# A change to a kernel

A Trainium2 kernel in raw Bass. Each change is traced through the code before it is run; then its result is given, and at the end why.

## The inputs

From the reference program:

~~~python
kernel_name = 'mk_xattn_ffn_d4_seqx_r8_a5e7b9'
~~~

The reference program's inputs, by name, type and shape:

~~~text
x: float32 [4, 256, 256]
ctx_512: float32 [4, 256, 64]
L0_xattn_W_k: float32 [64, 64]
L0_xattn_b_k: float32 [64]
L0_xattn_ln_gamma: float32 [256]
L0_xattn_ln_beta: float32 [256]
L0_ffn_router_weight: float32 [16, 256]
L0_ffn_w_gate: float32 [16, 176, 256]
L0_ffn_w_up: float32 [16, 176, 256]
L0_ffn_w_down: float32 [16, 256, 176]
L0_ffn_ws_gate: float32 [704, 256]
L0_ffn_ws_up: float32 [704, 256]
L0_ffn_ws_down: float32 [256, 704]
L0_ffn_w_shared_gate: float32 [1, 256]
L1_xattn_Wq: float32 [2048, 256]
L1_xattn_w_kc_q: float32 [16, 128, 192]
L1_xattn_w_kc_kv: float32 [16, 128, 64]
L1_xattn_W_qr: float32 [16, 192, 64]
L1_xattn_W_kr: float32 [16, 64, 64]
L1_xattn_Wo: float32 [256, 2048]
L1_ffn_w_gate: float32 [1024, 256]
L1_ffn_w_up: float32 [1024, 256]
L1_ffn_w_down: float32 [256, 1024]
L2_xattn_Wq: float32 [64, 64]
L2_xattn_Wk: float32 [64, 64]
L2_xattn_gamma_raw: float32 []
L2_ffn_router_w: float32 [8, 256]
L2_ffn_down_w: float32 [8, 16, 256]
L2_ffn_up_w: float32 [8, 256, 16]
L3_xattn_Wq: float32 [2048, 256]
L3_xattn_w_kc_q: float32 [16, 128, 192]
L3_xattn_w_kc_kv: float32 [16, 128, 64]
L3_xattn_W_qr: float32 [16, 192, 64]
L3_xattn_W_kr: float32 [16, 64, 64]
L3_xattn_Wo: float32 [256, 2048]
L3_ffn_router_w: float32 [16, 256]
L3_ffn_w_gate: float32 [16, 256, 176]
L3_ffn_w_up: float32 [16, 256, 176]
L3_ffn_w_down: float32 [16, 176, 256]
L3_ffn_sh_gate: float32 [256, 704]
L3_ffn_sh_up: float32 [256, 704]
L3_ffn_sh_down: float32 [704, 256]
L3_ffn_sh_gate_w: float32 [256, 1]
~~~

## The kernel

This version passes the check below. Parts that the changes do not touch are left out, as marked.

~~~python
from contextlib import ExitStack
import numpy as np
import concourse.bass as bass
from concourse import mybir
F32 = mybir.dt.float32
F32R = mybir.dt.float32r
BF16 = mybir.dt.bfloat16
U16 = mybir.dt.uint16
U32 = mybir.dt.uint32
ALU = mybir.AluOpType
ACT = mybir.ActivationFunctionType
AX = mybir.AxisListType
P = 128
B, S, D, C = 4, 256, 256, 64
T = B * S // P
TOK = B * S
KD = D // P
H, HK, CQ, R = 16, 128, 192, 64
CH = CQ // 2
E, FE, FS = 16, 176, 704
EX = E + 1
FT = (E * FE + FS + P - 1) // P
GRP = 2
NG = FT // GRP
LOOP = NG // 2
HALF = TOK // 2
TOPK = 4
I1 = 1024
KEEP = int(S * 0.3)
E2, IE2 = 8, 16
RNE = 1.5 * 2.0 ** 23
BIG = 3.0e38
class Chain:
    def __init__(self, eng, sem):
        self.eng, self.sem, self.base, self.at, self.trip = eng, sem, 0, 0, 0
    def __call__(self, ins):
        ins.then_inc(self.sem, 1)
        self.at += 1
        self.eng.wait_ge(self.sem, self.trip + self.base + self.at)
    def enter(self, i, first, per):
        self.base, self.at, self.first, self.per = self.base + self.at - first * per, 0, first, per
        self.trip = i * per
    def leave(self, trips):
        assert self.at == self.per, (self.at, self.per)
        self.base, self.at, self.trip = self.base + (self.first + trips) * self.per, 0, 0
def build(nc, a, out, stages=8):
    ctx = ExitStack()
    with ctx:
        def sb(name, shape, dt=F32):
            return ctx.enter_context(nc.sbuf_tensor(name, shape, dt))
        sems = {}
        def sem(name):
            if name not in sems:
                sems[name] = ctx.enter_context(nc.semaphore(name))
            return sems[name]
        PB = [ctx.enter_context(nc.psum_tensor(f"bank{i}", [P, 512], F32)) for i in range(8)]
        X = sb("X", [P, T, D])
        XN = sb("XN", [P, T, D])
        XT = sb("XT", [P, KD, TOK])
        A = sb("A", [P, T, S])
        ident = sb("ident", [P, P])
        identb = sb("identb", [P, P], BF16)
# ... lines 63 to 71 left out
        WB = sb("WB", [P, 3, 2048], BF16)
        WF = sb("WF", [P, 6144])
        RF = sb("RF", [P, 2048])
        PF = sb("PF", [P, 8, D])
        RAW = sb("RAW", [P, 2, 4352])
# ... lines 77 to 79 left out
        PH = sb("PH", [P, 10240])
        PR = sb("PR", [P, 9216], F32R)
        XTr = PR[:, 0:4096].rearrange("p (a k n) -> p a k n", a=2, k=KD)
# ... lines 83 to 93 left out
        SIM = PH[:, 8192:8192 + T * S].rearrange("p (t s) -> p t s", t=T)
# ... lines 95 to 106 left out
        SCT = PH[0:3 * EX, 5376:5888].bitcast(BF16)
        o = 5888
        pr = PH[:, o:o + T * EX].rearrange("p (t e) -> p t e", t=T); o += T * EX
        pm = PH[:, o:o + T * EX].rearrange("p (t e) -> p t e", t=T); o += T * EX
# ... lines 111 to 115 left out
        scp = PH[:, o:o + T * 3 * EX // 2].bitcast(BF16).rearrange("p (t c e) -> p t c e", t=T, c=3); o += T * 3 * EX // 2
# ... lines 117 to 121 left out
        PT = PH[:, 3072:4096].rearrange("p (q l s) -> p q l s", q=2, l=2)
        CC = PH[:, 4096:4608].rearrange("p (q s c) -> p q s c", q=2, s=2)
        CCT = PH[:, 4608:5120].rearrange("p (q s) -> p q s", q=2)
# ... lines 125 to 134 left out
        MF = WF[:, 0:2048].rearrange("p (k w) -> p k w", k=KD)
        GF = WF[:, 2048:3072].rearrange("p (h c) -> p h c", h=H)
# ... lines 137 to 145 left out
        XQ = PH[:, 0:1024].bitcast(BF16).rearrange("p (t d) -> p t d", t=T)
        XQT = PH[:, 1024:2048].bitcast(BF16).rearrange("p (k n) -> p k n", k=KD)
# ... lines 148 to 163 left out
        FUSED = (6, 5)
        def fused_bank(l, n):
            return PB[4 + n % 4] if l == 0 else PB[6 + n % 2]
# ... lines 167 to 180 left out
        FUSE_SHARE = [range(4 * FUSED[1] * t // T, 4 * FUSED[1] * (t + 1) // T) for t in range(T)]
        block = ctx.enter_context(nc.Block())
        FFN_AT = {1: 0, 7: 1}
# ... lines 184 to 196 left out
            def ffn_weights(f):
                w, sel = a[f"w{f}"], a["sel"]
                sp.wait_ge(sem("stage_done"), (1, 7)[f])
                for g in range(2):
                    sp.dma_start(ring[:, g, :], w[g]).then_inc(sem(f"w_full{g}"), 16)
                    sp.dma_start(selr[:, g, :].bitcast(U16), sel[:, g * 256:(g + 1) * 256]).then_inc(sem(f"sel_full{g}"), 16)
                with sp.Fori(1, LOOP) as i:
                    for g in range(2):
                        sp.wait_ge(sem("wd_low"), i * 4 + (4 * LOOP * f - 4 + 2 * (g + 1)))
                        sp.dma_start(ring[:, g, :], w[bass.ds(i * 2 + g, 1)].rearrange("g p w -> p (g w)")).then_inc(sem(f"w_full{g}"), 16)
                        sp.wait_ge(sem("spread_done"), i * 8 + (8 * LOOP * f - 8 + 4 * (g + 1)))
                        sp.dma_start(selr[:, g, :].bitcast(U16), sel[:, bass.ds(i * 512 + g * 256, 256)]).then_inc(sem(f"sel_full{g}"), 16)
            def attention_weights(l):
                for g in range(4):
                    if g >= 2:
                        sp.wait_ge(sem("fuse_done"), (0, 24)[l] + FUSED[l] * (g - 1))
                    for dst, name in ((rWq, "Wq"), (rWo, "Wo"), (rKv, "Kv"), (rKr, "Kr"), (rQr, "Qr")):
                        sp.dma_start(dst[:, g % 2], a[f"{name}{l}"][:, 4 * g:4 * g + 4, :]).then_inc(sem(f"raw_loaded{g % 2}"), 16)
                    if l == 0:
                        sp.dma_start(rKq[:, g % 2], a["Kq0"][:, 4 * g:4 * g + 4, :]).then_inc(sem(f"raw_loaded{g % 2}"), 16)
                    else:
                        sp.dma_start(rKqT[:, g % 2], a["Kq1"][:, :, 4 * g:4 * g + 4, :]).then_inc(sem(f"raw_loaded{g % 2}"), 16)
# ... lines 219 to 240 left out
        def _(pe):
            mm = nc.tensor.matmul
            def ln_transposes(k):
                for tg in range(2):
                    for kk in range(KD):
                        for q in range(4):
                            t = tg * 4 + q
                            pe.wait_ge(sem("ln_x"), 8 * k + t + 1)
                            last = nc.tensor.transpose(PB[tg * 2 + kk][:, q * P:(q + 1) * P],
                                                       XN[:, t, kk * P:(kk + 1) * P], ident[:, :])
                        last.then_inc(sem("ln_T"), 1)
                pe.wait_ge(sem("xt_act"), 2 * (k + 1))
                pe.wait_ge(sem("xt_dve"), 2 * (k + 1))
            def context():
                pe.wait_ge(sem("consts_loaded"), 16 * 11)
                pe.wait_ge(sem("ctx_ones"), 1)
                for n in range(2):
                    mm(PB[n][0:C, :], wkaug, ctxT[:, n * 512:(n + 1) * 512], start=True, stop=True).then_inc(sem("kvT_done"), 1)
                for t in range(T):
                    last = mm(PB[2][:, t * C:(t + 1) * C], ctxT[:, t * P:(t + 1) * P], wkaug, start=True, stop=True)
                last.then_inc(sem("kv_done"), 1)
                mm(PB[3][0:C, 0:C], wq2, wk2, start=True, stop=True).then_inc(sem("n2_done"), 1)
                pe.wait_ge(sem("n2_copied"), 1)
                for n in range(2):
                    mm(PB[4 + n][0:C, :], n2, ctxT[0:C, n * 512:(n + 1) * 512], start=True, stop=True).then_inc(sem("uT_done"), 1)
                pe.wait_ge(sem("kvr_ready"), 1)
                for n in range(2):
                    for q in range(4):
                        t = 4 * n + q
                        last = nc.tensor.transpose(PB[6 + n][:, q * P:(q + 1) * P],
                                                   kvdup[:, t, :, :].rearrange("p a c -> p (a c)"), ident[:, :])
                    last.then_inc(sem("kvrT_done"), 1)
# ... lines 273 to 275 left out
                for t in range(T):
                    b = t // 2
                    last = mm(PB[b][:, (t % 2) * S:(t % 2 + 1) * S], uT[:, t * P:(t + 1) * P], ctxT[0:C, b * S:(b + 1) * S],
                              start=True, stop=True)
                    if t % 2:
                        last.then_inc(sem("sim_done"), 1)
            def l0_attention():
                ln_transposes(0)
                pe.wait_ge(sem("kvrT_copied"), 2)
                for b in range(B):
                    for k in range(KD):
                        last = mm(PB[4 + b // 2][0:C, (b % 2) * S:(b % 2 + 1) * S], kv0[:, 2 * b + k, :],
                                  XT[:, k, b * S:(b + 1) * S], start=(k == 0), stop=(k == KD - 1))
                    if b % 2:
                        last.then_inc(sem("l0_out"), 1)
                pe.wait_ge(sem("l0_out_copied"), 2)
                for t in range(T):
                    b = t // 2
                    last = mm(PB[b][:, (t % 2) * S:(t % 2 + 1) * S], outT[:, t * P:(t + 1) * P], kvT0[:, b * S:(b + 1) * S],
                              start=True, stop=True)
                    if t % 2:
                        last.then_inc(sem("l0_sim"), 1)
            def ffn(f, lnk):
                ln_transposes(lnk)
                pe.wait_ge(sem("router_loaded"), 64)
                wr = wr01[:, f, :].rearrange("p (k e) -> p k e", k=KD)
                for t in range(T):
                    for k in range(KD):
                        last = mm(PB[0][:, t * EX:(t + 1) * EX], XT[:, k, t * P:(t + 1) * P], wr[:, k, :],
                                  start=(k == 0), stop=(k == KD - 1))
                last.then_inc(sem("logits"), 1)
                pe.wait_ge(sem("scores_split"), f + 1)
                scT = PB[1][:, :].bitcast(BF16)
                for t in range(T):
                    last = nc.tensor.transpose(scT[0:3 * EX, t * P:(t + 1) * P], scp[:, t, :, :].rearrange("p c e -> p (c e)"), identb[:, :])
                last.then_inc(sem("scoresT"), 1)
                pe.wait_ge(sem("scoresT_copied"), f + 1)
                base = f * 8 * LOOP
                HI_LO = ((0, 0), (0, 1), (1, 0))
                pe.wait_ge(sem("xtr_done"), 4 * (f + 1))
                def gate_up(i, u):
                    jj, half = u // 2 % 2, u % 2
                    n = i * 8 + (u + base)
                    if half == 0:
                        pe.wait_ge(sem("wg_high"), i * 4 + (u // 2 + 1 + base // 2))
                        pe.wait_ge(sem("wg_low"), i * 4 + (u // 2 + 1 + base // 2))
                    if not (isinstance(i, int) and i == 0 and u < 2):
                        pe.wait_ge(sem("h_done"), n - 1)
                    for dst, w, done in ((PB[u % 2], 0, "gate_done"), (PB[2 + u % 2], 256, "up_done")):
                        for k in range(KD):
                            for x, y in HI_LO:
                                last = mm(dst[:, :], WGr[:, x, jj, w + k * P:w + (k + 1) * P], XTr[:, y, k, half * HALF:(half + 1) * HALF],
                                          start=(k == 0 and x + y == 0), stop=(k == KD - 1 and x == 1))
                        last.then_inc(sem(done), 1)
                def spread(i, u):
                    g, jj, half = u // 4, u // 2 % 2, u % 2
                    if u % 4 == 0:
                        pe.wait_ge(sem(f"sel_full{g}"), i * 16 + (16 + 16 * LOOP * f))
                    pe.wait_ge(sem("silu_done"), i * 8 + (u + base + 1))
                    mm(PB[u % 2][:, :], selr[:, g, jj * P:(jj + 1) * P], SCT[:, half * HALF:(half + 1) * HALF],
                       start=True, stop=True).then_inc(sem("spread_done"), 1)
                def down(i, u, first=False):
                    jj, half = u // 2 % 2, u % 2
                    if half == 0:
                        pe.wait_ge(sem("wd_high"), i * 4 + (u // 2 + 1 + base // 2))
                        pe.wait_ge(sem("wd_low"), i * 4 + (u // 2 + 1 + base // 2))
                    pe.wait_ge(sem("h_low"), i * 8 + (u + base + 1))
                    for q in range(4):
                        for x, y in HI_LO:
                            last = mm(PB[4 + half * 2 + q // 2][:, (q % 2) * D:(q % 2 + 1) * D], HTr[:, x, u % 2, q * P:(q + 1) * P],
                                      WDr[:, y, jj, :], start=(first and q % 2 == 0 and x + y == 0), stop=False, skip_group_check=True)
                    last.then_inc(sem("down_done"), 1)
                def trip(i, first):
                    for u in range(8):
                        gate_up(i, u)
                        if not (first and u < 1):
                            spread(i if u else i - 1, (u - 1) % 8)
                        if not (first and u < 2):
                            down(i if u > 1 else i - 1, (u - 2) % 8, first=first and u - 2 < 2)
                trip(0, True)
                with pe.Fori(1, LOOP) as i:
                    trip(i, False)
                spread(LOOP - 1, 7)
                down(LOOP - 1, 6)
                down(LOOP - 1, 7)
            def fuse(l):
                for n in range(4 * FUSED[l]):
                    fuse_step(l, n)
                pe.wait_ge(sem("fuse_copied"), 24)
            def fuse_step(l, n):
                base = (0, 24)[l]
                g, part = divmod(n, FUSED[l])
                e = g % 2
                dst = fused_bank(l, n)
                ring = (4, 2)[l]
                if n >= ring:
                    pe.wait_ge(sem("fuse_copied"), base + n - ring + 1)
                if part == 0:
                    pe.wait_ge(sem(f"raw_loaded{g % 2}"), 96 * (2 * l + g // 2 + 1))
                    for q in range(4):
                        for half in range(2):
                            last = mm(dst[0:CH, (q * 2 + half) * C:(q * 2 + half + 1) * C], rQr[:, e, q, half * CH:(half + 1) * CH],
                                      rKr[:, e, q, :], start=True, stop=True)
                elif part == 1:
                    for q in range(4):
                        last = mm(dst[(q % 2) * C:(q % 2 + 1) * C, (q // 2) * D:(q // 2 + 1) * D], rKv[:, e, q, :], rWo[:, e, q, :],
                                  start=True, stop=True)
                elif l == 0:
                    k, q2 = divmod(part - 2, 2)
                    for q in range(2):
                        last = mm(dst[:, q * CQ:(q + 1) * CQ], rWq[:, e, 2 * q2 + q, k * P:(k + 1) * P], rKq[:, e, 2 * q2 + q, :],
                                  start=True, stop=True)
                elif part == 2:
                    pe.wait_ge(sem("fuse_copied"), base + 5 * g + 1)
                    for q in range(4):
                        for half in range(2):
                            last = mm(dst[:, q * C:(q + 1) * C], rKqT[:, e, half, q, :], RFv[:, 4 * g + q, half, :],
                                      start=(half == 0), stop=(half == 1))
                else:
                    pe.wait_ge(sem("fuse_copied"), base + 5 * g + 3)
                    k = part - 3
                    for q in range(4):
                        last = mm(dst[:, q * C:(q + 1) * C], rWq[:, e, q, k * P:(k + 1) * P], GF[:, 4 * g + q, :],
                                  start=True, stop=True)
                last.then_inc(sem("fuse_done"), 1)
            def attention(l, lnk):
                ln_transposes(lnk)
                def at(name, value):
                    if not isinstance(value, int) or value > 0:
                        pe.wait_ge(sem(name), value)
# ... lines 406 to 408 left out
                    def cols(m):
                        bb = b + m // H
                        return slice(bb * S, bb * S + S) if isinstance(b, int) else bass.ds(bb * S, S)
# ... lines 412 to 489 left out
            def quantized():
# ... lines 491 to 497 left out
                pe.wait_ge(sem("wq_ready"), 3)
                def gate_up(t):
                    if t:
                        pe.wait_ge(sem("q_silu"), t * 2)
                        pe.wait_ge(sem("q_h"), t * 2)
                    for m in range(2):
                        for c in range(2):
                            for k in range(KD):
                                last = mm(PB[2 * m + c][:, :], XQT[:, k, t * P:(t + 1) * P], WB[:, m, k * I1 + c * 512:k * I1 + c * 512 + 512],
                                          start=(k == 0), stop=(k == KD - 1))
                            last.then_inc(sem("q_gu"), 1)
                def down(t):
                    hT = PB[4][:, :].bitcast(BF16)
                    pe.wait_ge(sem("q_quant"), t + 1)
                    for c in range(8):
                        last = nc.tensor.transpose(hT[:, c * P:(c + 1) * P], hqb[:, c * P:(c + 1) * P], identb[:, :])
                    last.then_inc(sem("q_T"), 1)
                    pe.wait_ge(sem("q_Tcopied"), t + 1)
                    pe.wait_ge(sem("q_bank_free"), t + 1)
                    for c in range(8):
                        last = mm(PB[5][:, 0:D], hqT[:, c * P:(c + 1) * P], WB[:, 2, c * D:(c + 1) * D], start=(c == 0), stop=(c == 7))
                    last.then_inc(sem("q_down"), 1)
# ... lines 520 to 526 left out
                down(T - 1)
            def small_experts(lnk):
                ln_transposes(lnk)
                for t in range(T):
# ... lines 531 to 551 left out
            def adjacency():
                pe.wait_ge(sem("a_kept"), 1)
                for b in range(B):
                    for r in range(2):
                        for c in range(2):
                            last = nc.tensor.transpose(PB[b][:, r * S + c * P:r * S + (c + 1) * P], A[:, 2 * b + c, r * P:(r + 1) * P], ident[:, :])
                    last.then_inc(sem("aT_done"), 1)
# ... lines 559 to 577 left out
        def _(dve):
# ... lines 579 to 581 left out
            def done(ins):
                stage[0] += 1
                ins.then_inc(sem("stage_done"), 1)
                dve.wait_ge(sem("stage_done"), stage[0])
            def normalize(k, lnk):
                for t in range(T):
                    v.bn_stats(st6[:, t, :], X[:, t, :]).then_inc(sem("dve_stats"), 1)
                for t in range(T):
                    dve.wait_ge(sem("dve_stats"), 8 * k + t + 1)
                    last = v.bn_aggr(mv[:, t, :], st6[:, t, :])
                last.then_inc(sem("ln_stat"), 1)
                dve.wait_ge(sem("ln_std"), k + 1)
                link(v.reciprocal(rstd[:, :], rstd[:, :]))
                for t in range(T):
                    last = v.tensor_scalar(XN[:, t, :], X[:, t, :], mv[:, t, 0:1], rstd[:, t:t + 1], ALU.subtract, ALU.mult)
                    if lnk is not None:
                        last.then_inc(sem("ln_x"), 1)
                if lnk is None:
                    return link(last)
                for kk in range(KD):
                    dve.wait_ge(sem("ln_T"), 4 * lnk + 3 + kk)
                    v.tensor_copy(XT[:, kk, 512:1024], PB[2 + kk][:, :]).then_inc(sem("xt_dve"), 1)
            def context():
                v.memset(ones[:, :], 1.0).then_inc(sem("dve_chain"), 1); link.at += 1
# ... lines 606 to 630 left out
            def l0_attention():
# ... lines 632 to 642 left out
                for t in range(T):
                    last = v.tensor_scalar(XN[:, t, :], PB[t // 2][:, (t % 2) * S:(t % 2 + 1) * S], mv[:, t, 0:1],
                                           rstd[:, t:t + 1], ALU.subtract, ALU.mult)
                link(last)
                g8 = gam.unsqueeze(1).to_broadcast([P, T, D])
                b8 = bet.unsqueeze(1).to_broadcast([P, T, D])
                link(v.tensor_tensor(XN[:, :, :], XN[:, :, :], g8, ALU.mult))
                link(v.tensor_tensor(XN[:, :, :], XN[:, :, :], b8, ALU.add))
                link(v.tensor_reduce(sc8[:, 0, :], XN[:, :, :], AX.X, ALU.max))
                v.tensor_tensor(XN[:, :, :], XN[:, :, :], sc8[:, 0, :].unsqueeze(2).to_broadcast([P, T, D]), ALU.subtract)\
                    .then_inc(sem("l0_shift"), 1)
                dve.wait_ge(sem("l0_exp"), 1)
                link(v.tensor_reduce(sc8[:, 1, :], XN[:, :, :], AX.X, ALU.add))
                link(v.reciprocal(sc8[:, 2, :], sc8[:, 1, :]))
                for t in range(T):
                    last = v.scalar_tensor_tensor(X[:, t, :], XN[:, t, :], sc8[:, 2, t:t + 1], X[:, t, :], ALU.mult, ALU.add)
                done(last)
            def scores(f):
                lg = PB[0][:, 0:T * EX].rearrange("p (t e) -> p t e", t=T)
                over = lambda col: col.unsqueeze(2).to_broadcast([P, T, E])
                dve.wait_ge(sem("logits"), f + 1)
                link(v.tensor_reduce(sc8[:, 0, :], lg[:, :, 0:E], AX.X, ALU.max))
                v.tensor_tensor(pm[:, :, 0:E], lg[:, :, 0:E], over(sc8[:, 0, :]), ALU.subtract)
                v.tensor_scalar(pm[:, :, E:EX], lg[:, :, E:EX], -1.0, None, ALU.mult).then_inc(sem("logits_shifted"), 1)
                dve.wait_ge(sem("logits_exp"), f + 1)
                v.tensor_scalar(pm[:, :, E:EX], pr[:, :, E:EX], 1.0, None, ALU.add)
                link(v.tensor_reduce(sc8[:, 0, :], pr[:, :, 0:E], AX.X, ALU.add))
                link(v.reciprocal(sc8[:, 1, :], sc8[:, 0, :]))
                link(v.tensor_tensor(pk[:, :, :], pr[:, :, 0:E], over(sc8[:, 1, :]), ALU.mult))
                for t in range(T):
                    last = v.max(top8[:, t, :], pk[:, t, :])
                link(last)
                for t in range(T):
                    last = v.max_index(idx8[:, t, :], top8[:, t, :], pk[:, t, :])
                link(last)
                link(v.tensor_copy(idf[:, :, :], idx8[:, :, :]))
                dve.wait_ge(sem("router_loaded"), 64)
                io = iote[:, :].unsqueeze(1).to_broadcast([P, T, E])
                link(v.tensor_tensor(pm[:, :, 0:E], io, over(idf[:, :, 0]), ALU.is_equal))
                for c in range(1, TOPK):
                    link(v.tensor_tensor(pq[:, :, :], io, over(idf[:, :, c]), ALU.is_equal))
                    link(v.tensor_tensor(pm[:, :, 0:E], pm[:, :, 0:E], pq[:, :, :], ALU.add))
                link(v.tensor_tensor(pr[:, :, 0:E], pm[:, :, 0:E], pk[:, :, :], ALU.mult))
                if f == 1:
                    link(v.tensor_reduce(sc8[:, 0, :], pr[:, :, 0:E], AX.X, ALU.add))
                    link(v.tensor_scalar(sc8[:, 0, :], sc8[:, 0, :], 1e-9, None, ALU.max))
                    link(v.reciprocal(sc8[:, 1, :], sc8[:, 0, :]))
                    link(v.tensor_tensor(pr[:, :, 0:E], pr[:, :, 0:E], over(sc8[:, 1, :]), ALU.mult))
                link(v.reciprocal(pr[:, :, E:EX], pm[:, :, E:EX]))
                link(v.tensor_copy(scp[:, :, 0, :], pr))
                link(v.tensor_tensor(pr, pr, scp[:, :, 0, :], ALU.subtract))
                link(v.tensor_copy(scp[:, :, 1, :], pr))
                link(v.tensor_tensor(pr, pr, scp[:, :, 1, :], ALU.subtract))
                v.tensor_copy(scp[:, :, 2, :], pr).then_inc(sem("scores_split"), 1)
                dve.wait_ge(sem("scoresT"), f + 1)
                v.tensor_copy(SCT, PB[1][0:3 * EX, :].bitcast(BF16)).then_inc(sem("scoresT_copied"), 1)
            PER_TILE = 2 * ((KEEP - 1) // 8) + 3
            def keep_neighbours(t, u):
                row = bass.ds(t, 1) if not isinstance(t, int) else slice(t, t + 1)
                spacer = lambda: v.tensor_copy(small[:, 9:10], small[:, 0:1])
                rounds = (KEEP - 1) // 8
                if u == 0:
                    link(v.tensor_copy(twork.unsqueeze(1), SIM[:, row, :]))
                for _ in range(2 if u < rounds // 2 else rounds % 2 if u == rounds // 2 else 0):
                    spacer()
                    link(v.max(tmax, twork))
                    spacer()
                    link(v.match_replace(twork, tmax, twork, -BIG))
                if u == 7:
                    spacer()
                    link(v.max(tmax, twork))
                    last_kept = (KEEP - 1) % 8
                    link(v.scalar_tensor_tensor(A[:, row, :], SIM[:, row, :], tmax[:, last_kept:last_kept + 1], A[:, row, :],
                                                ALU.is_ge, ALU.mult))
            def ffn(f, stage, lnk):
                normalize(stage, lnk)
                scores(f)
                base = f * 8 * LOOP
                if f == 0:
                    dve.wait_ge(sem("sim_sigmoid"), 1)
                for kk in range(KD):
                    for tg in range(2):
                        dve.wait_ge(sem("xtr_high"), 4 * f + 2 * kk + tg + 1)
                        n5 = slice(tg * 512, tg * 512 + 512)
                        v.tensor_tensor(XTr[:, 1, kk, n5], XT[:, kk, n5], XTr[:, 0, kk, n5].bitcast(F32), ALU.subtract)\
                            .then_inc(sem("xtr_done"), 1)
                def low(n, u):
                    dve.wait_ge(sem("h_high"), n + 1)
                    v.tensor_tensor(HTr[:, 1, u % 2, :], tmu[:, u % 2, :], HTr[:, 0, u % 2, :].bitcast(F32), ALU.subtract)\
                        .then_inc(sem("h_low"), 1)
                def unit(i, u):
                    n = i * 8 + (u + base)
                    first = isinstance(i, int)
                    dve.wait_ge(sem("silu_done"), n + 1)
                    dve.wait_ge(sem("up_done"), n + 1)
                    v.tensor_tensor(tmu[:, u % 2, :], sil[:, u % 2, :], PB[2 + u % 2][:, :], ALU.mult).then_inc(sem("t_done"), 1)
                    dve.wait_ge(sem("t_done"), n + 1)
                    dve.wait_ge(sem("spread_done"), n + 1)
                    v.tensor_tensor(tmu[:, u % 2, :], tmu[:, u % 2, :], PB[u % 2][:, :], ALU.mult).then_inc(sem("h_done"), 1)
                    low(n, u)
                    if f == 0:
                        if first:
                            keep_neighbours(0, u)
                        else:
                            keep_neighbours(i, u)
                for u in range(8):
                    unit(0, u)
                with dve.Fori(1, LOOP) as i:
                    if f == 0:
                        link.enter(i, 1, PER_TILE)
                    for u in range(8):
                        unit(i, u)
                if f == 0:
                    link.leave(LOOP - 1)
                    for t in range(LOOP, T):
                        for u in range(8):
                            keep_neighbours(t, u)
                dve.wait_ge(sem("down_done"), 8 * LOOP * (f + 1))
                for q in range(4):
                    xs = X[:, 2 * q:2 * q + 2, :]
                    last = v.tensor_tensor(xs, xs, PB[4 + q][:, :].rearrange("p (s d) -> p s d", s=2), ALU.add)
                done(last)
            def attention(l, stage_, lnk):
                normalize(stage_, lnk)
                if l == 0:
                    dve.wait_ge(sem("rope_loaded"), 32)
                def at(name, value):
                    if not isinstance(value, int) or value > 0:
                        dve.wait_ge(sem(name), value)
                def step(b, h):
                    hb, pb = b * H + l * B * H, b * 8 + l * B * 8
                    inside = lambda m: not isinstance(b, int) or 0 <= b * H + m < B * H
                    m = h + 4
                    if l == 0 and inside(m):
# ... lines 777 to 811 left out
                for h in range(H + 5):
                    step(B - 1, h)
                    if l == 0 and stages >= 4 and 2 <= h < 11:
# ... lines 815 to 822 left out
                        else:
                            dve.wait_ge(sem("wq_part"), 2 * m + 2)
                            v.tensor_scalar(WB[:, m, :], w, RNE, None, ALU.subtract).then_inc(sem("wq_ready"), 1)
                dve.wait_ge(sem("y_added"), B * (l + 1))
                done(v.tensor_copy(small[:, 8:9], small[:, 0:1]))
            def quantized():
# ... lines 829 to 835 left out
                link(v.tensor_scalar(qt, qt, 127.0, RNE, ALU.min, ALU.add))
                v.tensor_scalar(XQ.rearrange("p t d -> p (t d)"), qt, RNE, None, ALU.subtract).then_inc(sem("xq_ready"), 1)
                dve.wait_ge(sem("w_scales"), 1)
                v.tensor_copy(hs[:, 0:1], amax[:, 0:1]).then_inc(sem("q_bank_free"), 1)
# ... lines 840 to 843 left out
                def col(ap, t):
                    return ap[:, t:t + 1] if isinstance(t, int) else ap[:, bass.ds(t, 1)]
                def hidden(t):
# ... lines 847 to 861 left out
                    if not isinstance(t, int):
                        dve.wait_ge(sem("q_T"), t)
                    v.tensor_scalar(hqb, hq, RNE, None, ALU.subtract).then_inc(sem("q_quant"), 1)
                def add(t, before):
                    dve.wait_ge(sem("q_down"), t + 1 - before)
                    xs = X[:, t:t + 1, :] if isinstance(t, int) else X[:, bass.ds(t - before, 1), :]
                    ysc = ys8[:, t:t + 1] if isinstance(t, int) else ys8[:, bass.ds(t - before, 1)]
                    last = v.scalar_tensor_tensor(xs, PB[5][:, 0:D].unsqueeze(1), ysc, xs, ALU.mult, ALU.add)
                    return last
# ... lines 871 to 877 left out
            def adjacency():
                normalize(4, None)
                v.tensor_scalar(small[:, 4:5], small[:, 3:4], -1.0, 1.0, ALU.mult, ALU.add)
                link(v.tensor_scalar(small[:, 5:6], small[:, 3:4], 0.5, None, ALU.mult))
                for b in range(B):
                    dve.wait_ge(sem("aT_done"), b + 1)
                    ab = A[:, 2 * b:2 * b + 2, :]
                    last = v.tensor_tensor(ab, ab, PB[b][:, :].rearrange("p (s l) -> p s l", s=2), ALU.add)
                link(last)
                link(v.scalar_tensor_tensor(X[:, :, :], XN[:, :, :], small[:, 4:5], X[:, :, :], ALU.mult, ALU.add))
                done(v.scalar_tensor_tensor(X[:, :, :], A[:, :, :], small[:, 5:6], X[:, :, :], ALU.mult, ALU.add))
            def small_experts(lnk):
                normalize(5, lnk)
                lg = PB[4][:, 0:T * E2].rearrange("p (t e) -> p t e", t=T)
# ... lines 892 to 894 left out
                link(v.tensor_reduce(sc8[:, 0, :], lg, AX.X, ALU.max))
                v.tensor_tensor(pm[:, :, e8], lg, over(sc8[:, 0, :]), ALU.subtract).then_inc(sem("logits2_shifted"), 1)
                dve.wait_ge(sem("logits2_exp"), 1)
                link(v.tensor_reduce(sc8[:, 0, :], pr[:, :, e8], AX.X, ALU.add))
# ... lines 899 to 913 left out
                a4 = a2.rearrange("p t (e i) -> p t e i", e=E2)
                v.tensor_tensor(a4, a4, pr[:, :, e8].unsqueeze(3).to_broadcast([P, T, E2, IE2]), ALU.mult).then_inc(sem("a2_ready"), 1)
                dve.wait_ge(sem("a2T_done"), 2)
                v.tensor_copy(a2T[:, 512:1024], PB[1][:, :]).then_inc(sem("a2T_copied"), 1)
# ... lines 918 to 942 left out
        def _(act):
            sc = nc.scalar
            def normalize(k, lnk):
                act.wait_ge(sem("ln_stat"), k + 1)
                sc.activation(rstd[:, :], mv[:, :, 1], ACT.Sqrt, bias=epsc[:, 0:1]).then_inc(sem("ln_std"), 1)
                for kk in range(KD if lnk is not None else 0):
                    act.wait_ge(sem("ln_T"), 4 * lnk + 1 + kk)
                    sc.copy(XT[:, kk, 0:512], PB[kk][:, :]).then_inc(sem("xt_act"), 1)
            def context():
                for n in range(2):
                    act.wait_ge(sem("kvT_done"), n + 1)
                    sc.copy(kvT0[:, n * 512:(n + 1) * 512], PB[n][0:C, :]).then_inc(sem("kvT_copied"), 1)
                for n in range(2):
                    act.wait_ge(sem("kvrT_done"), n + 1)
                    sc.copy(kvrT[:, n * 512:(n + 1) * 512], PB[6 + n][:, :]).then_inc(sem("kvrT_copied"), 1)
                act.wait_ge(sem("sim_copied"), 4)
                sc.activation(A[:, :, :], SIM[:, :, :], ACT.Sigmoid, scale=1.0 / 16.0).then_inc(sem("sim_sigmoid"), 1)
                act.wait_ge(sem("consts_loaded"), 16 * 11)
                sc.activation(small[:, 3:4], small[:, 0:1], ACT.Sigmoid)
            def fuse(l, some):
                for n in some:
                    act.wait_ge(sem("fuse_done"), (0, 24)[l] + n + 1)
                    fuse_copy(l, n, sc.copy).then_inc(sem("fuse_copied"), 1)
            def l0_attention():
                normalize(0, 0)
                for n in range(2):
                    act.wait_ge(sem("l0_out"), n + 1)
                    sc.activation(outT[:, n * 512:(n + 1) * 512], PB[4 + n][0:C, :], ACT.Copy, scale=D ** -0.5).then_inc(sem("l0_out_copied"), 1)
                act.wait_ge(sem("l0_stat"), 1)
                sc.activation(rstd[:, :], mv[:, :, 1], ACT.Sqrt, bias=epsc[:, 1:2]).then_inc(sem("l0_std"), 1)
                fuse(0, range(12))
                act.wait_ge(sem("l0_shift"), 1)
                sc.activation(XN[:, :, :], XN[:, :, :], ACT.Exp).then_inc(sem("l0_exp"), 1)
                fuse(0, range(12, 24))
            def ffn(f, stage, lnk):
                normalize(stage, lnk)
                act.wait_ge(sem("logits_shifted"), f + 1)
                sc.activation(pr[:, :, :], pm[:, :, :], ACT.Exp).then_inc(sem("logits_exp"), 1)
                base = f * 8 * LOOP
                act.wait_ge(sem("xt_dve"), 2 * (lnk + 1))
                for kk in range(KD):
                    for tg in range(2):
                        n5 = slice(tg * 512, tg * 512 + 512)
                        sc.copy(XTr[:, 0, kk, n5], XT[:, kk, n5]).then_inc(sem("xtr_high"), 1)
                def split(i, j, down):
                    n = i * 4 + (j + base // 2)
                    ahead = isinstance(i, int) and i == 0 and j < 2
                    if down:
                        if not ahead:
                            act.wait_ge(sem("down_done"), i * 8 + (2 * j - 2 + base))
                        sc.copy(WDr[:, 0, j % 2, :], ring[:, j // 2 % 2, j % 2 * 768 + 512:j % 2 * 768 + 768]).then_inc(sem("wd_high"), 1)
                    else:
                        if j % 2 == 0:
                            act.wait_ge(sem(f"w_full{j // 2 % 2}"), (i + j // 4) * 16 + (16 + 16 * LOOP * f))
                        if not ahead:
                            act.wait_ge(sem("up_done"), i * 8 + (2 * j - 2 + base))
                        sc.copy(WGr[:, 0, j % 2, :], ring[:, j // 2 % 2, j % 2 * 768:j % 2 * 768 + 512]).then_inc(sem("wg_high"), 1)
                def high(i, u):
                    n = i * 8 + (u + base)
                    act.wait_ge(sem("h_done"), n + 1)
                    if not (isinstance(i, int) and i == 0 and u < 2):
                        act.wait_ge(sem("down_done"), n - 1)
                    sc.copy(HTr[:, 0, u % 2, :], tmu[:, u % 2, :]).then_inc(sem("h_high"), 1)
                def unit(i, u):
                    n = i * 8 + (u + base)
                    act.wait_ge(sem("gate_done"), n + 1)
                    if not (isinstance(i, int) and i == 0 and u < 2):
                        act.wait_ge(sem("t_done"), n - 1)
                    sc.activation(sil[:, u % 2, :], PB[u % 2][:, :], ACT.Silu).then_inc(sem("silu_done"), 1)
                    if u % 2 == 0 and not (isinstance(i, int) and i == LOOP - 1 and u == 6):
                        split(i, u // 2 + 1, False)
                    if u % 2 == 0:
                        split(i, u // 2, True)
                    high(i, u)
                split(0, 0, False)
                for u in range(8):
                    unit(0, u)
                with act.Fori(1, LOOP - 1) as i:
                    for u in range(8):
                        unit(i, u)
                for u in range(8):
                    unit(LOOP - 1, u)
            def attention(l, stage, lnk):
                normalize(stage, lnk)
                def at(name, value):
                    if not isinstance(value, int) or value > 0:
                        act.wait_ge(sem(name), value)
                def step(b, h):
                    hb, pb = b * H + l * B * H, b * 8 + l * B * 8
                    inside = lambda m: not isinstance(b, int) or 0 <= b * H + m < B * H
                    if h % 2 and inside(h + 1):
                        m = (h + 1) // 2
                        at("qc_done", (hb + (2 * m + 2)) if l == 0 else (pb + (m + 1 + B * 8)))
                        src = PB[4] if l == 0 else PB[0]
                        sc.copy(qcT[:, m % 8, :], src[:, 0:S]).then_inc(sem("qc_copied"), 1)
                    if inside(h):
                        at("max_done", hb + (h + 1))
                        at("pt_done", hb + (h - 1))
                        for s in range(2):
                            last = sc.activation(Ex[:, h % 2, s, :], PB[1 + h % 2][:, s * S:(s + 1) * S], ACT.Exp, bias=nmx[:, h % 4, s:s + 1])
                        last.then_inc(sem("exp_done"), 1)
                    if h % 2 == 0 and inside(h - 4):
                        m = (h - 4) // 2
                        at("cct_done", pb + (m + 1))
                        at("y_done", pb + (m - 1))
                        sc.copy(CCT[:, m % 2, :], PB[6][:, 0:S]).then_inc(sem("cct_copied"), 1)
                for h in range(-4, H):
                    step(0, h)
                    if l == 0 and stages >= 4 and h in (9, 11, 13):
                        m = (h - 9) // 2
                        act.wait_ge(sem("w1ffn_loaded"), 16)
                        sc.activation(WB[:, m, :], rF[:, m, :], ACT.Abs, accum_out=wsum[:, m:m + 1]).then_inc(sem("w_abs"), 1)
                with act.Fori(1, B - 1) as b:
                    for h in range(H):
# ... lines 1057 to 1059 left out
            def quantized():
                normalize(3, None)
                act.wait_ge(sem("xqT_done"), 1)
                sc.copy(XQT[:, 0, :], PB[0][:, :].bitcast(BF16)).then_inc(sem("xqT_copied"), 1)
                act.wait_ge(sem("q_scale"), 1)
                for t in range(T):
                    if t:
                        act.wait_ge(sem("q_h"), t * 2)
                    for c in range(2):
                        act.wait_ge(sem("q_gu"), t * 4 + (c + 1))
                        sc.activation(silq[:, c * 512:(c + 1) * 512], PB[c][:, :], ACT.Silu, scale=sg8[:, t:t + 1]).then_inc(sem("q_silu"), 1)
                    if stages >= 5:
                        fuse(1, FUSE_SHARE[t])
                    if t:
                        act.wait_ge(sem("q_T"), t)
                        sc.copy(hqT, PB[4][:, :].bitcast(BF16)).then_inc(sem("q_Tcopied"), 1)
                act.wait_ge(sem("q_T"), T)
                sc.copy(hqT, PB[4][:, :].bitcast(BF16)).then_inc(sem("q_Tcopied"), 1)
            def small_experts(lnk):
                normalize(5, lnk)
                act.wait_ge(sem("logits2_shifted"), 1)
                sc.activation(pr[:, :, 0:E2], pm[:, :, 0:E2], ACT.Exp).then_inc(sem("logits2_exp"), 1)
                for n in range(2):
                    act.wait_ge(sem("h2_done"), n + 1)
                    sc.activation(a2[:, 4 * n:4 * n + 4, :], PB[5 + n][:, :].rearrange("p (t n) -> p t n", t=4), ACT.Silu)\
                        .then_inc(sem("silu2_done"), 1)
                act.wait_ge(sem("a2T_done"), 1)
                sc.copy(a2T[:, 0:512], PB[0][:, :]).then_inc(sem("a2T_copied"), 1)
            context()
            act.wait_ge(sem("eps_set"), 2)
# ... lines 1090 to 1092 left out
            if stages >= 3:
                attention(0, 2, 2)
            if stages >= 4:
                quantized()
            if stages >= 5:
                normalize(4, None)
            if stages >= 6:
                small_experts(3)
            if stages >= 7:
                attention(1, 6, 4)
            if stages >= 8:
                ffn(1, 7, 5)
        @block.gpsimd
        def _(pool):
            g = nc.gpsimd
            g.memset(neg1[:, :], -1.0).then_inc(sem("neg1_set"), 1)
            def ffn(f):
                base = f * 8 * LOOP
                def split(i, j, down):
                    n = i * 4 + (j + base // 2)
                    lo, hi = (512, 768) if down else (0, 512)
                    dst, name = (WDr, "wd") if down else (WGr, "wg")
                    pool.wait_ge(sem(name + "_high"), n + 1)
                    g.tensor_tensor(dst[:, 1, j % 2, :], ring[:, j // 2 % 2, j % 2 * 768 + lo:j % 2 * 768 + hi], dst[:, 0, j % 2, :].bitcast(F32),
                                    ALU.subtract).then_inc(sem(name + "_low"), 1)
                def trip(i):
                    for j in range(4):
                        if not (isinstance(i, int) and i == LOOP - 1 and j == 3):
                            split(i, j + 1, False)
                        split(i, j, True)
                split(0, 0, False)
                trip(0)
                with pool.Fori(1, LOOP - 1) as i:
                    trip(i)
                trip(LOOP - 1)
            def attention(l):
                pool.wait_ge(sem("stage_done"), (2, 6)[l])
                def at(name, value):
                    if not isinstance(value, int) or value > 0:
                        pool.wait_ge(sem(name), value)
                def step(b, h):
                    hb, pb = b * H + l * B * H, b * 8 + l * B * 8
                    inside = lambda m: not isinstance(b, int) or 0 <= b * H + m < B * H
                    m = h + 4
                    if l == 0 and inside(m):
                        at("rope_read", hb + (m + 1))
                        at("qc_done", hb + (m - 1))
                        for half in range(2):
                            lo, hi = slice(half * S, half * S + S), slice((1 - half) * S, (1 - half) * S + S)
                            last = g.tensor_tensor(qr[:, m % 2, lo], r1[:, m % 2, lo], r2[:, m % 2, hi], ALU.add)
                        last.then_inc(sem("rope_done"), 1)
                    if h == -1 or h == H - 1 and inside(H):
                        bb = b + (h + 1) // H
                        at("score_done", hb + (h + 1))
# ... lines 1147 to 1152 left out
                for h in range(-4, H):
                    step(0, h)
                if l == 0 and stages >= 4:
                    weight_scales()
                with pool.Fori(1, B - 1) as b:
# ... lines 1158 to 1161 left out
            def weight_scales():
                pool.wait_ge(sem("w_abs"), 3)
                pool.wait_ge(sem("neg1_set"), 1)
                g.partition_all_reduce(wtot[:, :], wsum[:, :], P, bass.bass_isa.ReduceOp.add).then_inc(sem("pool_chain"), 1)
                pool.wait_ge(sem("pool_chain"), 1)
                g.tensor_scalar(wsum[:, :], wtot[:, :], 1.0 / (D * I1), 1e-5, ALU.mult, ALU.add).then_inc(sem("w_scales"), 1)
                pool.wait_ge(sem("w_scales"), 1)
                g.tensor_tensor(winv[:, :], wsum[:, :], neg1[:, :], ALU.pow).then_inc(sem("winv_ready"), 1)
            if stages >= 2:
# ... lines 1171 to 1177 left out
def bf16_of_01(ones):
    return np.where(ones > 0, 0x3F80, 0).astype(np.uint16)
# ... lines 1180 to 1195 left out
    def groups(gate, up, down):
        pad = lambda w: np.concatenate([w, np.zeros((FT * P - w.shape[0], w.shape[1]), w.dtype)], 0)
        gu = [pad(w).reshape(NG, GRP, P, KD, P).transpose(0, 4, 1, 3, 2) for w in (gate, up)]
        dn = pad(down).reshape(NG, GRP, P, 1, D).transpose(0, 2, 1, 3, 4)
        flat = lambda w: w.reshape(NG, P, GRP, -1)
        return c(np.concatenate([flat(w) for w in gu + [dn]], 3).reshape(NG, P, -1))
# ... lines 1202 to 1224 left out
    def rope(length, dim):
        inv = (np.float32(1.0) / np.power(np.float32(10000.0), np.arange(0, dim, 2, dtype=np.float32) / np.float32(dim))).astype(np.float32)
        ang = np.arange(length, dtype=np.float32)[:, None] * inv[None]
        return np.repeat(np.sin(ang), 2, -1), np.repeat(np.cos(ang), 2, -1)
# ... lines 1229 to 1235 left out
STAGES = 8
def kernel(**inputs):
    import concourse.bacc as bacc
    from concourse.bass_utils import run_bass_kernel_spmd as run
    nc = bacc.Bacc("TRN2", target_bir_lowering=False, num_devices=1)
    arrays, aps = {}, {}
    for name, v in layouts(inputs).items():
        arrays[f"in_{name}"] = v
        aps[name] = nc.dram_tensor(f"in_{name}", v.shape, mybir.dt.from_np(v.dtype), kind="ExternalInput").ap()
    out = nc.dram_tensor("out", (B, S, D), F32, kind="ExternalOutput").ap()
    build(nc, aps, out, STAGES)
    r = run(nc, [arrays], core_ids=[0])
    return r.results[0]["out"]
~~~

## The check

Each version is built for the chip and then run in the instruction-level simulator with its race detector on. The run must end, and the outputs must be finite and agree with the reference within bounds. A version can fail by a data race, a semaphore race, a deadlock, NaN or inf, wrong values, a read of memory that it has not written, or a refusal by the build. The simulator fills memory that was never written with NaN and refuses most reads of bytes that still belong to an earlier tile.

## Change 1, to the kernel above

~~~diff
--- before.py
+++ after.py
@@ -301,15 +301,9 @@
                 wr = wr01[:, f, :].rearrange("p (k e) -> p k e", k=KD)
                 for t in range(T):
                     for k in range(KD):
-                        last = mm(PB[0][:, t * EX:(t + 1) * EX], XT[:, k, t * P:(t + 1) * P], wr[:, k, :],
+                        last = mm(PB[4][:, t * EX:(t + 1) * EX], XT[:, k, t * P:(t + 1) * P], wr[:, k, :],
                                   start=(k == 0), stop=(k == KD - 1))
                 last.then_inc(sem("logits"), 1)
-                pe.wait_ge(sem("scores_split"), f + 1)
-                scT = PB[1][:, :].bitcast(BF16)
-                for t in range(T):
-                    last = nc.tensor.transpose(scT[0:3 * EX, t * P:(t + 1) * P], scp[:, t, :, :].rearrange("p c e -> p (c e)"), identb[:, :])
-                last.then_inc(sem("scoresT"), 1)
-                pe.wait_ge(sem("scoresT_copied"), f + 1)
                 base = f * 8 * LOOP
                 HI_LO = ((0, 0), (0, 1), (1, 0))
                 pe.wait_ge(sem("xtr_done"), 4 * (f + 1))
@@ -345,13 +339,24 @@
                             last = mm(PB[4 + half * 2 + q // 2][:, (q % 2) * D:(q % 2 + 1) * D], HTr[:, x, u % 2, q * P:(q + 1) * P],
                                       WDr[:, y, jj, :], start=(first and q % 2 == 0 and x + y == 0), stop=False, skip_group_check=True)
                     last.then_inc(sem("down_done"), 1)
+                def scores_transposed():
+                    pe.wait_ge(sem("scores_split"), f + 1)
+                    scT = PB[5][:, :].bitcast(BF16)
+                    for t in range(T):
+                        last = nc.tensor.transpose(scT[0:3 * EX, t * P:(t + 1) * P], scp[:, t, :, :].rearrange("p c e -> p (c e)"), identb[:, :])
+                    last.then_inc(sem("scoresT"), 1)
+                    pe.wait_ge(sem("scoresT_copied"), f + 1)
                 def trip(i, first):
                     for u in range(8):
-                        gate_up(i, u)
+                        if not (first and u < 2):
+                            gate_up(i, u)
                         if not (first and u < 1):
                             spread(i if u else i - 1, (u - 1) % 8)
                         if not (first and u < 2):
                             down(i if u > 1 else i - 1, (u - 2) % 8, first=first and u - 2 < 2)
+                gate_up(0, 0)
+                gate_up(0, 1)
+                scores_transposed()
                 trip(0, True)
                 with pe.Fori(1, LOOP) as i:
                     trip(i, False)
@@ -658,7 +663,7 @@
                     last = v.scalar_tensor_tensor(X[:, t, :], XN[:, t, :], sc8[:, 2, t:t + 1], X[:, t, :], ALU.mult, ALU.add)
                 done(last)
             def scores(f):
-                lg = PB[0][:, 0:T * EX].rearrange("p (t e) -> p t e", t=T)
+                lg = PB[4][:, 0:T * EX].rearrange("p (t e) -> p t e", t=T)
                 over = lambda col: col.unsqueeze(2).to_broadcast([P, T, E])
                 dve.wait_ge(sem("logits"), f + 1)
                 link(v.tensor_reduce(sc8[:, 0, :], lg[:, :, 0:E], AX.X, ALU.max))
@@ -695,7 +700,7 @@
                 link(v.tensor_tensor(pr, pr, scp[:, :, 1, :], ALU.subtract))
                 v.tensor_copy(scp[:, :, 2, :], pr).then_inc(sem("scores_split"), 1)
                 dve.wait_ge(sem("scoresT"), f + 1)
-                v.tensor_copy(SCT, PB[1][0:3 * EX, :].bitcast(BF16)).then_inc(sem("scoresT_copied"), 1)
+                v.tensor_copy(SCT, PB[5][0:3 * EX, :].bitcast(BF16)).then_inc(sem("scoresT_copied"), 1)
             PER_TILE = 2 * ((KEEP - 1) // 8) + 3
             def keep_neighbours(t, u):
                 row = bass.ds(t, 1) if not isinstance(t, int) else slice(t, t + 1)
@@ -720,12 +725,6 @@
                 base = f * 8 * LOOP
                 if f == 0:
                     dve.wait_ge(sem("sim_sigmoid"), 1)
-                for kk in range(KD):
-                    for tg in range(2):
-                        dve.wait_ge(sem("xtr_high"), 4 * f + 2 * kk + tg + 1)
-                        n5 = slice(tg * 512, tg * 512 + 512)
-                        v.tensor_tensor(XTr[:, 1, kk, n5], XT[:, kk, n5], XTr[:, 0, kk, n5].bitcast(F32), ALU.subtract)\
-                            .then_inc(sem("xtr_done"), 1)
                 def low(n, u):
                     dve.wait_ge(sem("h_high"), n + 1)
                     v.tensor_tensor(HTr[:, 1, u % 2, :], tmu[:, u % 2, :], HTr[:, 0, u % 2, :].bitcast(F32), ALU.subtract)\
@@ -976,8 +975,6 @@
                 fuse(0, range(12, 24))
             def ffn(f, stage, lnk):
                 normalize(stage, lnk)
-                act.wait_ge(sem("logits_shifted"), f + 1)
-                sc.activation(pr[:, :, :], pm[:, :, :], ACT.Exp).then_inc(sem("logits_exp"), 1)
                 base = f * 8 * LOOP
                 act.wait_ge(sem("xt_dve"), 2 * (lnk + 1))
                 for kk in range(KD):
@@ -1015,6 +1012,8 @@
                         split(i, u // 2, True)
                     high(i, u)
                 split(0, 0, False)
+                act.wait_ge(sem("logits_shifted"), f + 1)
+                sc.activation(pr[:, :, :], pm[:, :, :], ACT.Exp).then_inc(sem("logits_exp"), 1)
                 for u in range(8):
                     unit(0, u)
                 with act.Fori(1, LOOP - 1) as i:
@@ -1108,6 +1107,11 @@
             g.memset(neg1[:, :], -1.0).then_inc(sem("neg1_set"), 1)
             def ffn(f):
                 base = f * 8 * LOOP
+                for n in range(4):
+                    kk, n5 = n // 2, slice(n % 2 * 512, n % 2 * 512 + 512)
+                    pool.wait_ge(sem("xtr_high"), 4 * f + n + 1)
+                    g.tensor_tensor(XTr[:, 1, kk, n5], XT[:, kk, n5], XTr[:, 0, kk, n5].bitcast(F32), ALU.subtract)\
+                        .then_inc(sem("xtr_done"), 1)
                 def split(i, j, down):
                     n = i * 4 + (j + base // 2)
                     lo, hi = (512, 768) if down else (0, 512)
~~~

### Trace

1. The hunks in order:
   - PE `ffn`: router logits move from `PB[0]` to `PB[4]`; the transpose block leaves its place before the `xtr_done` wait.
   - PE: that block becomes `scores_transposed()` with `scT` in `PB[5]`. `gate_up(0, 0)` and `gate_up(0, 1)` run before it, and `trip` skips them when `first and u < 2`.
   - DVE `scores`: `lg` reads `PB[4]`, and the SCT copy reads `PB[5]`.
   - DVE `ffn`: the four `XTr[:, 1]` subtractions (`xtr_high` waits, `xtr_done` increments) are removed.
   - ACT `ffn`: the wait on `logits_shifted` and the Exp move after the `xtr_high` copies and `split(0, 0, False)`.
   - Pool `ffn`: four subtractions are added at its head, waiting on `xtr_high` and incrementing `xtr_done`.

2. Is `PB[4]` free when the logits are written?
   - For f=0, `fuse(0)` uses `PB[4 + n % 4]`, and PE ends it with `pe.wait_ge(sem("fuse_copied"), 24)`. ACT issues all 24 copies inside `l0_attention`, and `outT` copies of `PB[4 + n]` are met by `l0_out_copied`. The call site of `fuse(0)` is left out. Even so, ACT's 24 copies precede its `normalize` for ffn 0 in program order, and PE waits for `xt_act` before the logits.
   - For f=1, readers in attention are partly left out. ACT's precede its `xt_act` increments and DVE's precede its `ln_x`/`xt_dve` increments, and `ln_transposes` waits for both in full. Pool cannot read PSUM.
   - Those waits cover `PB[5]` too.

3. Can `down` write `PB[4]` while DVE still reads the logits? The readers are `tensor_reduce`, `tensor_tensor` and the `-1.0` `tensor_scalar`, which increments `logits_shifted`. ACT's Exp follows, then DVE's `logits_exp` wait, and finally `scores_split` = f+1. PE waits for that in `scores_transposed`, which precedes `trip(0, True)`, where the first `down` is at u=2. The chain closes the bank.

4. Does `down` inherit bad accumulate bits from the new tenants?
   - Down unit 0 has half=0 and writes `PB[4]` and `PB[5]`; at q=0 and q=2, `start` is True for the (0,0) product.
   - Output spans 128 partitions, so by the Trainium skill's PSUM page a first matmul clears bits over the whole 2 KiB bank on all quadrants written.
   - q=1 and q=3 then find clear bits and overwrite. Logit and transpose residue is gone.

5. Does gate/up collide with anything when moved ahead?
   - `gate_up(0,0)` writes `PB[0]` and `PB[2]`; `gate_up(0,1)` writes `PB[1]` and `PB[3]`.
   - Their last readers are the XT copies, and PE has waited for `xt_act` and `xt_dve`. During these matmuls DVE reads `PB[4]` only, ACT's silu reads `PB[0]` after `gate_done`, and the transposes go to `PB[5]`.
   - The PSUM page makes the conflict per bank and quadrant; the banks differ throughout.

6. Does the new PE order hang? For f=0 (`base`=0):
   - ACT does the XT copies, four `xtr_high`, then `split(0,0,False)` (w_full0 ≥ 16) giving `wg_high`=1.
   - Pool does four subtractions, giving `xtr_done`=4, then `wg_low`=1.
   - PE passes `xtr_done` ≥ 4, `wg_high` ≥ 1 and `wg_low` ≥ 1. It runs two gate_ups and stops at `scores_split` ≥ 1.
   - ACT, independent of PE's gate matmuls, passes `logits_shifted` and gives `logits_exp`. DVE reaches `scores_split`; PE transposes; DVE copies SCT; `scoresT_copied`=1.
   - None of these needs `h_done` or `spread_done`, so no cycle appears.

7. After that, trip 0.
   - u=0 does nothing. u=1 does `spread(0, 0)` into `PB[0]` after `silu_done` ≥ 1. u=2 does `gate_up(0,2)` after `h_done` ≥ 1, then `spread(0,1)` and `down(0,0)`.
   - Counts: `gate_done` and `up_done` reach 2 before spread 0, as they did with the old order.
   - A middle trip i=3, u=0: `gate_up` waits `h_done` ≥ 23, spread is unit 7 of trip 2, down is unit 6 of trip 2. `first` is False, so nothing is skipped.
   - The tail after the loop, `spread(LOOP-1, 7)` and two downs, is untouched. Each unit is issued once.
   - SCT is read first at u=1, after PE's `scoresT_copied` wait, and by then it is written.

8. Do Pool's added reads follow their writers?
   - n=0..3 gives kk=0,0,1,1 and column halves 0,1,0,1, which is the order of ACT's copies. With `xtr_high` ≥ 4f+n+1, the high part of exactly that block is complete.
   - XT columns 0:512 come from ACT before its copies. Columns 512:1024 come from DVE, and ACT waits `xt_dve` ≥ 2*(lnk+1) before any `xtr_high`. The order carries through to Pool.
   - Operands are fp32 in SBUF with the F32R destination, the same kind `split` writes on Pool; no PSUM is involved. Each Q7 core stays on its own 16 partitions, so the cross-core hazard in the Trainium skill's GPSIMD page does not arise.

9. Do the later uses of XT and XTr wait for Pool? PE waits `xtr_done` ≥ 4(f+1), four increments per f from Pool alone, so 4 then 8. That wait is ahead of every gate matmul and hence before any later `ln_T` that lets XT be overwritten. The f=1 writes come after `ln_T` for lnk=5, when PE has passed its earlier reads of PR.

10. What did the removed or moved waits protect?
    - DVE lost `xtr_high`. Its later work waits on `silu_done`, `up_done` and `spread_done`, each further downstream; `sim_sigmoid` stays for A.
    - ACT now writes `XTr[:, 0]` and `WGr[:, 0, 0]` before `logits_shifted`. Its `ln_T` and `xt_dve` waits already place this after PE's earlier matmuls and DVE's stage.
    - The Exp output `pr` and input `pm` lie from PH 5888 upward, while SCT ends there. Layout lines for WGr, sil and tmu are left out, but those buffers were already live beside SCT, and XTr fills PR 0:4096.
    - No `link` count changes, since the removed DVE instructions used `xtr_done`. `PER_TILE` is intact.

11. Closing weight: no fault was found on the printed lines. The riskiest new access is the logits in `PB[4]`, a bank `down` later accumulates in. It is closed by `pe.wait_ge(sem("scores_split"), f + 1)` and the start on `down`'s first product. The second risk, Pool's reads of XT, is closed by ACT's `xt_dve` wait ahead of `xtr_high`. The forecast is a pass, with small doubt left for the unprinted attention lines.

Verdict before the run: it passes the check (chance of passing: 88 in 100).

### Result

The version failed with a data race.

~~~text
RaceCondition: Single-core race (core 0)
READ(XT) without proper synchronization with prior op WRITE(XT) which is Activation instruction #39, but this READ is only synchronized with Activation instructions through #38.
Prior Instruction I-7262 : ACT TensorCopy wait:S[ln_T]>=5 out=[dt.float32@XT_set:[[2048, 128], [1, 512]]] in=[dt.float32@bank0_set:[[512, 128], [1, 512]]]  update:S[xt_act]++1
Current Instruction I-7266 : ACT TensorCopy wait:S[xt_dve]>=4 out=[dt.float32r@PR_set:[[9216, 128], [1, 512]]] in=[dt.float32@XT_set:[[2048, 128], [1, 512]]]  update:S[xtr_high]++1
~~~

## Trying a fix

The message pairs two ACT instructions. I-7262, ACT's #39, is `normalize`'s kk=0 copy into XT columns 0:512: `ln_T` >= 4*1+1 = 5. I-7266 is `ffn`'s first read of them: its `xt_dve` >= 2*(1+1) = 4 counts DVE's copies of columns 512:1024, and ACT is known complete only through #38. Before the change, `logits_shifted` stood between them: PE waits for `xt_act` before the logits, DVE shifts the logits, then ACT goes on. Moving that wait below `split(0, 0, False)` removed the proof of completion; program order alone does not supply it. ACT must wait for both of its XT copies, `xt_act` >= 2*(lnk+1). One wait beside the `xt_dve` wait serves kk=0 and kk=1, f=0 and f=1, and Pool's reads through `xtr_high`, while the Exp stays late.

~~~diff
--- before.py
+++ after.py
@@ -977,4 +977,5 @@
                 normalize(stage, lnk)
                 base = f * 8 * LOOP
+                act.wait_ge(sem("xt_act"), 2 * (lnk + 1))
                 act.wait_ge(sem("xt_dve"), 2 * (lnk + 1))
                 for kk in range(KD):
~~~

Each `normalize` with an `lnk` adds two to `xt_act`, so the wait asks for 4 at lnk=1 and 12 at lnk=5, as PE does. Both increments stand earlier in ACT's order and need nothing from later ACT work, so no deadlock arises. The remaining risk is a hidden second fault: silu and the splits can now overlap DVE's scores, and the layout lines of `sil`, `WGr` and `WDr` are left out. A pass is likely. Chance of passing: 88 in 100.

The patched version passed the check.

The pass confirms that the `xt_act` wait closes the reported race, and with it ACT's reads for kk=1 and at f=1; the patched version was not run on a chip. It is a real cure and keeps every move of change 1. Given up is only the freedom to start the XTr copies before both XT copies have completed. The forecast's worry about `sil`, `WGr` and `WDr` rested on left-out lines, and no fault showed there.

## Why change 1 failed

The deciding rule is the race detector's, shown by its message: issue order on ACT does not complete an earlier write, so a read of the same bytes needs a wait or an explicit drain that proves the write done.

The Trainium skill's Vector engine page measures a same-engine stale read on ScalarE only for an accumulator output used as `scale`. Here at least one other ACT copy stands between each write and its read, so harm on a chip is unclear.

The trace in hindsight. Step 8 went wrong: "XT columns 0:512 come from ACT before its copies." That is program order on ACT, which does not complete the write that ACT's own copy reads; the step asked only about Pool's reads, and the `xt_dve` wait it named is for the other half only.

Step 10 set out to ask what the moved wait protected, yet placed ACT's earlier writes only against PE's matmuls and DVE's stage, and then checked buffer ranges. It did not follow `logits_shifted` back through `logits` to PE's `xt_act` wait. Step 11 repeated the omission: it weighed Pool's reads of XT, named `xt_dve` as their closing line, and did not ask about ACT's own reads.

The printed code showed it: `xt_act` is waited on only in PE's `ln_transposes` among the printed lines of the failing version, and DVE raises `xt_dve` after `ln_T` alone. `Chain`, which waits after every increment on the same engine, also hints that this kernel does not rely on issue order.

To carry over. When a wait moves below a same-engine read, trace the semaphore chain behind that wait back to each earlier write by that engine, and check that a remaining wait before the read still proves that write complete.
